# A change to a kernel

A Trainium2 kernel in raw Bass. Each change is traced through the code before it is run; then its result is given, and at the end why.

## The inputs

The reference program's inputs, by name, type and shape:

~~~text
x: float32 [4, 512, 128]
ctx_1024: float32 [4, 32, 128]
mask_BxSxS2_bf1: bool [4, 512, 32]
mask_BxS2_bf1: bool [4, 32]
mask_BxS2_ff1: float32 [4, 32]
L0_xattn_qkv_w: float32 [384, 128]
L0_xattn_qkv_b: float32 [384]
L0_xattn_sa_out_w: float32 [128, 128]
L0_xattn_sa_out_b: float32 [128]
L0_xattn_in_proj_w: float32 [384, 128]
L0_xattn_in_proj_b: float32 [384]
L0_xattn_mha_out_w: float32 [128, 128]
L0_xattn_mha_out_b: float32 [128]
L0_xattn_lin1_w: float32 [512, 128]
L0_xattn_lin1_b: float32 [512]
L0_xattn_lin2_w: float32 [128, 512]
L0_xattn_lin2_b: float32 [128]
L0_xattn_ln1_g: float32 [128]
L0_xattn_ln1_b: float32 [128]
L0_xattn_ln2_g: float32 [128]
L0_xattn_ln2_b: float32 [128]
L0_xattn_ln3_g: float32 [128]
L0_xattn_ln3_b: float32 [128]
L0_ffn_w_switch: float32 [128, 8]
L0_ffn_b_switch: float32 [8]
L0_ffn_w1: float32 [8, 128, 512]
L0_ffn_b1: float32 [8, 512]
L0_ffn_w2: float32 [8, 512, 128]
L0_ffn_b2: float32 [8, 128]
L1_xattn_Wq: float32 [128, 128]
L1_xattn_Wkv: float32 [128, 256]
L1_xattn_Wo: float32 [128, 128]
L1_ffn_slot_query: float32 [1, 16, 128]
L1_ffn_d_Wq: float32 [128, 128]
L1_ffn_d_Wk: float32 [128, 128]
L1_ffn_d_Wv: float32 [128, 128]
L1_ffn_d_Wo: float32 [128, 128]
L1_ffn_d_bq: float32 [128]
L1_ffn_d_bk: float32 [128]
L1_ffn_d_bv: float32 [128]
L1_ffn_d_bo: float32 [128]
L1_ffn_c_Wq: float32 [128, 128]
L1_ffn_c_Wk: float32 [128, 128]
L1_ffn_c_Wv: float32 [128, 128]
L1_ffn_c_Wo: float32 [128, 128]
L1_ffn_c_bq: float32 [128]
L1_ffn_c_bk: float32 [128]
L1_ffn_c_bv: float32 [128]
L1_ffn_c_bo: float32 [128]
L1_ffn_e_ln_g: float32 [16, 128]
L1_ffn_e_ln_b: float32 [16, 128]
L1_ffn_e_W1: float32 [16, 128, 512]
L1_ffn_e_b1: float32 [16, 512]
L1_ffn_e_Wg: float32 [16, 128, 512]
L1_ffn_e_bg: float32 [16, 512]
L1_ffn_e_W2: float32 [16, 512, 128]
L1_ffn_e_b2: float32 [16, 128]
L2_xattn_Wq: float32 [64, 128]
L2_xattn_Wk: float32 [64, 128]
L2_xattn_Wv: float32 [64, 128]
L2_xattn_Wout: float32 [128, 64]
L2_ffn_w_g: float32 [128, 8]
L2_ffn_c_fc: float32 [8, 128, 512]
L2_ffn_c_proj: float32 [8, 512, 128]
L3_xattn_wq: float32 [128, 128]
L3_xattn_bq: float32 [128]
L3_xattn_wk: float32 [128, 128]
L3_xattn_bk: float32 [128]
L3_xattn_wv: float32 [128, 128]
L3_xattn_bv: float32 [128]
L3_xattn_wo: float32 [128, 128]
L3_xattn_bo: float32 [128]
L3_ffn_router_w: float32 [8, 128]
L3_ffn_w1: float32 [8, 128, 256]
L3_ffn_b1: float32 [8, 256]
L3_ffn_w2: float32 [8, 256, 128]
L3_ffn_b2: float32 [8, 128]
~~~

## The kernel

This version passes the check below. Parts that the changes do not touch are left out, as marked.

~~~python
from contextlib import ExitStack
import numpy as np
import concourse.bass as bass
from concourse import mybir
ALU = mybir.AluOpType
ACT = mybir.ActivationFunctionType
AX = mybir.AxisListType
F32 = mybir.dt.float32
BF16 = mybir.dt.bfloat16
F32R = mybir.dt.float32r
U8 = mybir.dt.uint8
U32 = mybir.dt.uint32
P = 128
B = 4
S = 512
D = 128
NK = 32
C = S // P
E = 8
# ... lines 20 to 78 left out
BUSY = 14
# ... lines 80 to 92 left out
def turns(k, t):
    return sum(len(tiles_of(i)) for i in range(k)) + sum(i <= t for i in tiles_of(k))
def wavefront(make, seq, late=None, rising=None):
# ... lines 96 to 178 left out
def build(nc, ins, out):
    ctx = ExitStack()
    with ctx:
        def sb(name, shape, dt=F32):
            return ctx.enter_context(nc.sbuf_tensor(name, shape, dt))
# ... lines 184 to 186 left out
        def sem(name):
            return ctx.enter_context(nc.semaphore(name))
# ... lines 189 to 195 left out
        xT = sb("xT", [P, B, S])
        qTR = under("qTR", [P, B, S])
# ... lines 198 to 215 left out
        moe_w = sb("moe_w", [P, E, 1024])
# ... lines 217 to 231 left out
        kr = under("kr", [P, NL0])
        kr_w = sb("kr_w", [P, NL0])
# ... lines 234 to 246 left out
        rz = sb("rz", [P, S])
        ring_flat = ring[:, :, :].rearrange("p a b -> p (a b)")
        w3 = moe_w[:, 0:E // 2, :].rearrange("p a (c n) -> p (a c) n", c=2)
        w1_high = {"m2": ring_r[:, :, :].rearrange("p a b -> p (a b)")[:, 0:E * 512].rearrange("p (e n) -> p e n", e=E),
                   "m3": moe_r[:, E // 2:E // 2 + E // 4, :].rearrange("p a (c n) -> p (a c) n", c=4)}
        w1_low = {"m2": moe_r[:, :, 0:512],
                  "m3": moe_r[:, 0:E // 2, :].rearrange("p a (c n) -> p (a c) n", c=2)[:, :, 0:256]}
        VB["L3"] = ring_flat[:, E * 512:E * 512 + B * D].rearrange("p (b w) -> p b w", b=B)
        KB["L3"] = r.rearrange("p (b c) d -> p b (c d)", b=B)
# ... lines 256 to 265 left out
        kf_t = xT[:, 0, 0:2 * B * NK]
# ... lines 267 to 272 left out
        lg = sb("lg", [P, B * C, E])
        lg2 = sb("lg2", [P, B * C, E])
        ga = sb("ga", [P, B * C, E])
# ... lines 276 to 281 stand in the diff
        gm = sb("gm", [P, B * C])
        gs = sb("gs", [P, B * C])
        gate = sb("gate", [P, B * C, E])
        slot = sb("slot", [P, 2 * B * C])
        have = sb("have", [P, 2 * B * C])
# ... lines 287 to 319 left out
        hid = flat[:, 2570:7690].rearrange("p (g f n) -> p g f n", g=2, f=4)
# ... lines 321 to 324 left out
        tok_d = {"m2": nc.dram_tensor("tok2", (E * CAP2, D + 1), F32, kind="Internal").ap()}
        res_d = {"m0": nc.dram_tensor("res0", (B * S, D), F32, kind="Internal").ap(),
                 "m2": nc.dram_tensor("res2", (2 * B * S, D), F32, kind="Internal").ap()}
        ps = [ctx.enter_context(nc.psum_tensor(f"ps{i}", [P, 512], F32)) for i in range(8)]
# ... lines 329 to 345 left out
        gy_mm, gy_sb = sem("gy_mm"), sem("gy_sb")
# ... lines 347 to 355 left out
        tok_ready, turned, xT_ready = sem("tok_ready"), sem("turned"), sem("xT_ready")
# ... lines 357 to 366 left out
        h_mm, h_act, y_mm, y_used = sem("h_mm"), sem("h_act"), sem("y_mm"), sem("y_used")
        lg_mm, oh_ready, cum_mm = sem("lg_mm"), sem("oh_ready"), sem("cum_mm")
        gate_e, gate_ep, gate_ready, gT_mm, gT_sb, gb_mm = (sem(n) for n in ("gate_e", "gate_ep", "gate_ready", "gT_mm", "gT_sb", "gb_mm"))
        centred = sem("centred")
        dq_mm, qblk_ready, dv_mm, dv_sb, da_mm, att_ready = (
            sem(n) for n in ("dq_mm", "qblk_ready", "dv_mm", "dv_sb", "da_mm", "att_ready"))
# ... lines 373 to 379 stand in the diff
        def W(name):
            return sq[:, slice(*SQ_AT[name])]
        def V(name, i=0, n=None):
# ... lines 383 to 388 left out
        ident = K("ident")
        def bc(ap, shape, axes):
            for i in axes:
                ap = ap.unsqueeze(i)
            return ap.to_broadcast(shape)
        units0 = {"m0": 0, "whole": 4 * E, "m2": 4 * E + C * (B - 1)}
        done0 = {"m0": 0, "whole": E, "m2": E + B - 1}
        cols = lambda c: slice(P * c, P * c + P)
        KV = {"L0": 0, "CB": 1, "L3": 2}
# ... lines 398 to 405 left out
        def slot_unit(j):
# ... lines 407 to 409 left out
            if i < 2 * RING:
                return moe_w[:, :, :].rearrange("p a b -> p (a b)")[:, 1536 * (i - RING):1536 * (i - RING + 1)][:, at]
            if i == 2 * RING:
                return kv[:, at]
            return kr_w[:, at] if j % 3 < 2 else rz[:, :]
        EY_ALL = 2 * SE // 3 + QK
        PLACED = {"m0": dict(cap=CAP0, eg=2, ranks=1, whole=0), "m2": dict(cap=CAP2, eg=1, ranks=2, whole=1)}
        for a in PLACED.values():
            a["nb"] = a["cap"] // P
            a["n"] = E - a["whole"]
# ... lines 420 to 424 left out
        done0["last"] = done0["m2"] + PLACED["m2"]["n"] * PLACED["m2"]["nb"]
# ... lines 426 to 429 left out
        def moe_load(sp, name, w, F, done):
            for e in range(E):
# ... lines 432 to 443 stand in the diff
        @block.sync
        def _(sp):
# ... lines 446 to 453 left out
            moe_load(sp, "m0", moe_w, 512, ld_m0)
            sp.wait_ge(zeroed, 1)
            for name, a in PLACED.items():
# ... lines 457 to 479 left out
            def rows_away():
                for t in range(B):
                    sp.wait_ge(tok_ready, 4 * told(ROW_TURN) + t + 1)
                    sp.wait_ge(tok_act, 4 * ROW_SCALE + t + 1)
                    sp.dma_start(row_d[t * S:(t + 1) * S, :].rearrange("(c p) d -> p c d", p=P), xn[:, C * t:C * t + C, :]).then_inc(rows_eb_out, 16)
            def placed_traffic(name, k):
# ... lines 486 to 489 left out
                for g in range(a["groups"] if name == "m2" else 0):
                    if g >= 2:
                        sp.wait_ge(gT_s, g0 + g - 1)
                    rows = slice((a["whole"] + g) * a["gb"] * P, (a["whole"] + g + 1) * a["gb"] * P)
                    sp.dma_start(xg[:, g % 2, 0:a["gb"] * (D + 1)].rearrange("p (b d) -> p b d", d=D + 1),
                                 tok_d[name][rows, :].rearrange("(p b) d -> p b d", p=P)).then_inc(g_ld[g % 2], 16)
                for i in range(2):
                    sp.wait_ge(gy_st[i], stores(name, (a["n"] + 1 - i) // 2))
                for t in range(B):
                    if name == "m0":
                        sp.dma_start(yg0[:, C * t:C * t + C, :], res_d[name][t * S:(t + 1) * S, :].rearrange("(c p) d -> p c d", p=P)).then_inc(back[t], 16)
                    else:
                        sp.dma_start(yg[:, t, :, :, :].rearrange("p k c d -> p (k c) d"),
                                     res_d[name][2 * t * S:2 * (t + 1) * S, :].rearrange("(p a) d -> p a d", p=P)).then_inc(back[t], 16)
# ... lines 504 to 518 left out
            sp.wait_ge(gy_mm, done0["last"] + 1)
# ... lines 520 to 525 left out
        def _(pe):
# ... lines 527 to 532 left out
            def turn(src, width, affine, fold):
# ... lines 534 to 561 left out
            def project(name):
# ... lines 563 to 565 left out
                width = w.shape[1]
                def stage(t):
                    pe.wait_ge(xT_ready, turns(k, t))
                    mm(ps[2 * t + 1][0:width, :], w, xT[:, t, :], start=True, stop=True).then_inc(proj_mm, 1)
                return stage
            def out_tokens(name):
                w = wout[name]
                width = w.shape[0]
                k = n["turn"] - 1
                tok = told(k)
                def stage(t):
                    if t not in tiles_of(k):
                        pe.wait_ge(tok_ready, 4 * tok + t + 1)
                    else:
                        pe.wait_ge(xT_ready, turns(k, t))
# ... lines 581 to 586 left out
            def up(f):
                k, blk = n["turn"] - 1, n["blk"]
                n["blk"] += 1
                def stage(t):
                    if f == 0:
                        pe.wait_ge(xT_ready, turns(k, t))
# ... lines 593 to 595 left out
                    mm(ps[2 * t + 1 - f % 2][:, :], W("L0l1")[:, cols(f)], xT[:, t, :], start=True, stop=True).then_inc(blk_mm[t], 1)
# ... lines 597 to 639 left out
            def prob(name, g0):
# ... lines 641 to 644 left out
                rows = PD // a["G"]
# ... lines 646 to 659 left out
            def mix(name):
# ... lines 661 to 687 left out
            def fscore(name):
                k, R = n["turn"] - 1, ATT[name]["R"]
                n["smax"] += 1
                def stage(t):
                    pe.wait_ge(xT_ready, turns(k, t))
# ... lines 693 to 700 left out
            def fout(name):
                k = n["turn"] - 1
                def stage(t):
                    pe.wait_ge(xT_ready, turns(k, t))
# ... lines 705 to 712 left out
            def router(name):
                k = n["turn"] - 1
                n["normed"] += name == "wr2"
                def stage(t):
                    pe.wait_ge(xT_ready, turns(k, t))
# ... lines 718 to 723 left out
            def values():
                k = n["turn"] - 1
                def stage(t):
                    pe.wait_ge(xT_ready, turns(k, t))
# ... lines 728 to 807 left out
            make = dict(sum=sum_fetched, turn=turn, project=project, fuse=fuse, keys=keys, out=out_tokens, up=up, down=down, score=score, maxima=maxima, prob=prob,
                        mix=mix, fscore=fscore, fsoft=fsoft, fout=fout, router=router, values=values, dscore=dscore, dturn=dturn,
                        daverage=daverage, count=count, invert=invert, scale=scale)
            def prepare(name, keys):
# ... lines 812 to 815 left out
                kb_, vb_ = (0, 1) if name == "L3" else (6, 7)
# ... lines 817 to 824 left out
                if name == "L3":
                    pe.wait_ge(k_sb, k + 1)
                    pe.wait_ge(v_sb, k + 1)
            def fold_weights():
# ... lines 829 to 837 left out
                mm(ps[5][:, P:P + E], rz[:, 0:P], W("wr2"), start=True, stop=True).then_inc(f_mm, 1)
            def fold_values():
                for b in range(B):
                    mm(ps[3][:, cols(b)], vf_t["L1"][:, b, :, :, :].rearrange("p c h k -> p (c h k)"), W("L1o"), start=True, stop=True)
                for b in range(B):
                    last = mm(ps[4][:, cols(b)], vf_t["L2"][:, b, :, :].rearrange("p c k -> p (c k)"), wout2[:, :], start=True, stop=True)
# ... lines 844 to 852 stand in the diff
                    last = mm(o[:, (c + 1) * E:], ones[:, :], bc(oh[:, nb + c, :], [P, nb - 1 - c, E], [1]),
                              start=False, stop=c == nb - 2)
                last.then_inc(cum_mm, 1)
            def keep_busy(bank, times):
                for _ in range(times):
                    mm(bank[:, :], ones[:, :], bc(tri[:, :], [P, C, P], [1]), start=True, stop=True)
            def product(o, high, low, x_high_, x_low_):
                mm(o, high, x_high_, start=True, stop=False)
                mm(o, high, x_low_, start=False, stop=False)
# ... lines 862 to 903 stand in the diff
                    fold_weights()
                if name == "m2":
                    whole_expert(loaded)
                    pe.wait_ge(idx_ready, 2 * B + 1)
# ... lines 908 to 919 stand in the diff
                    else:
                        pe.wait_ge(r_ld[g], 16 * gb)
                    if g >= 1:
                        pe.wait_ge(gT_s, g0 + g)
                    for b in range(gb):
                        last = nc.tensor.transpose(ps[b // 4][:, cols(b % 4)], xg[:, g % 2, b * (D + 1):b * (D + 1) + D] if name == "m2" else xg0[:, g * gb + b, :], ident)
                    last.then_inc(gT_m, 1)
                    n["g"] += 1
                def hidden(i, between=None):
                    g, e = i // eg, i + a["whole"]
                    pe.wait_ge(gT_s, g0 + g + 1)
                    at = (i % eg) * a["cap"]
                    if name == "m0" and i == 0:
                        pe.wait_ge(qblk_ready, 1)
                    for f in range(4):
                        if name == "m0" and i == 0 and f == 3:
                            pe.wait_ge(f_sb, 2)
                        if name == "m2" and i == 0 and f == 2:
                            turn_group(1)
                        for j in range(a["pieces"]):
                            u = n["h"] - h0
                            if u >= 4:
                                pe.wait_ge(h_act, n["h"] - 3)
                            tokens = slice(at + j * N, at + (j + 1) * N)
                            if name == "m2":
                                high, low = w1_high[name][:, e, cols(f)], w1_low[name][:, e, cols(f)]
                                product(ps[2 + u % 4][:, 0:N], high, low, xg_high[:, g % 2, tokens], xg_low[:, g % 2, tokens])
                            else:
                                mm(ps[2 + u % 4][:, 0:N], moe_w[:, e, cols(f)], xgT[:, g % 2, tokens],
                                   start=True, stop=True).then_inc(h_mm, 1)
                            n["h"] += 1
                        if between:
                            between(f)
                    if i % eg == eg - 1 and g + 2 < a["groups"]:
                        turn_group(g + 2)
                    return n["h"]
                def results(i, units, blocks=range(nb)):
                    e = i + a["whole"]
                    pe.wait_ge(h_act, units)
                    for b in blocks:
# ... lines 960 to 965 stand in the diff
                                      start=f == 0, stop=f == 3 and bias is None)
                        if bias is not None:
                            last = mm(o, ident[0:E, e:e + 1].to_broadcast([E, P]), bias[:, :], start=False, stop=True)
                        last.then_inc(gy_mm, 1)
                turn_group(0)
                units = hidden(0)
# ... lines 972 to 974 left out
                for i in range(early):
                    nxt = hidden(i + 1) if i + 1 < a["n"] else None
                    results(i, units)
                    units = nxt
                if name == "m0":
                    fold_values()
                else:
                    between = lambda f: results(early, units, (range(0, 2), range(2, 4), range(4, nb), ())[f])
                    results(early + 1, hidden(early + 1, between))
            def mix_product(e, t, f, bank):
                product(bank, w1_high["m3"][:, e, cols(f)], w1_low["m3"][:, e, cols(f)], qTR[:, t, :], xnR[:, t, :])
                n["h"] += 1
            mix_units = []
            def first():
                def stage(t):
# ... lines 990 to 996 stand in the diff
                return stage
            make["first"] = first
            def mixture(w, F, loaded, bias):
                FC = F // P
                units = list(mix_units)
                def hidden(i):
                    e, t = divmod(i, B)
                    for f in range(FC):
                        pe.wait_ge(h_act, n["h"] - 5)
                        mix_product(e, t, f, ps[(i * FC + f) % 6][:, :])
                    return n["h"]
                def outputs(i):
                    pe.wait_ge(h_act, units[i])
                    if i >= B:
                        pe.wait_ge(y_used, B + i - 1)
                    elif i >= 2:
# ... lines 1013 to 1019 left out
                def gates_turned():
                    pe.wait_ge(gate_ready, 1)
                    pe.wait_ge(y_used, 3)
                    nc.tensor.transpose(ps[6][:, 0:P], gate[:, :, :].rearrange("p a b -> p (a b)"), ident).then_inc(gT_mm, 1)
# ... lines 1024 to 1034 left out
                pe.wait_ge(h_act, units[B - 1])
# ... lines 1036 to 1045 left out
            def slot_experts():
# ... lines 1047 to 1053 left out
                nc.tensor.transpose(ps[2][:, 0:P], hrow, ident).then_inc(slot_mm, 1)
# ... lines 1055 to 1084 left out
                nc.tensor.transpose(ps[7][:, 0:P], orow[:, :], ident).then_inc(slot_mm, 1)
# ... lines 1086 to 1089 left out
            pe.wait_ge(gy_st[1], stores("m0", PLACED["m0"]["n"] // 2))
            keep_busy(ps[2], BUSY - 4)
# ... lines 1092 to 1094 left out
            placed("m2", 1, ld_m2, None, ["L3"])
            whole_expert(ld_m2, True)
            keep_busy(ps[2], BUSY_RETURN)
# ... lines 1098 to 1100 left out
        def _(act):
            A = nc.scalar.activation
            n = dict(turn=0, proj=0, blk=0, h=0, moe=0, norm=0, scale=0, smax=0)
            def turn(src, width, affine, fold):
                k = n["turn"]
                n["turn"] += 1
                def stage(t):
                    if t not in tiles_of(k):
                        return
                    act.wait_ge(turned, turns(k, t))
                    if affine:
                        A(xT[:, t, :], ps[2 * t][:, :], ACT.Identity, bias=V("b" + affine), scale=V("g" + affine)).then_inc(xT_ready, 1)
                    elif src == "soft":
# ... lines 1114 to 1120 stand in the diff
                            A(qTR[:, t, :], ps[2 * t][:, :], ACT.Identity).then_inc(x_high, 1)
                return stage
            def project(name):
# ... lines 1124 to 1126 left out
                def stage(t):
                    act.wait_ge(proj_mm, 4 * k + t + 1)
                    A(qT[:, t, :], ps[2 * t + 1][:, :], ACT.Identity, bias=V(bias) if bias else 0.0).then_inc(proj_ready, 1)
                    if name in ("L0q", "CBq", "L3q"):
                        A(qR[:, t, :], ps[2 * t + 1][:, :], ACT.Identity,
                          bias=V(bias) if bias else 0.0).then_inc(qR_ready, 1)
                return stage
            def prob(name, g0):
# ... lines 1135 to 1138 left out
                def stage(t):
                    if name == "L3":
                        act.wait_ge(set_up, 3)
                    bias = m3c[:, t:t + 1] if name == "L3" else 0.0
                    for g in range(g0, g0 + m):
                        act.wait_ge(blk_mm[t], blk + g - g0 + 1)
                        A(big[0:RB, g, t, :], ps[2 * t + 1 - g % 2][0:RB, :], ACT.Exp, bias=bias, scale=a["scale"]).then_inc(blk_sb[t], 1)
# ... lines 1146 to 1159 left out
            def up(f):
                blk = n["blk"]
                n["blk"] += 1
                def stage(t):
                    act.wait_ge(blk_mm[t], blk + 1)
                    A(big[:, f, t, :], ps[2 * t + 1 - f % 2][:, :], ACT.Relu, bias=V("L0bl1", f)).then_inc(blk_sb[t], 1)
# ... lines 1166 to 1174 left out
            def dturn():
                def stage(t):
                    for g in range(2):
                        act.wait_ge(dp_mm[t], g + 1)
                        A(big[:, 2 + g, t, :], ps[2 * t + 1 - g][:, :], ACT.Identity).then_inc(dp_sb[t], 1)
# ... lines 1180 to 1196 left out
            def round_keys(name):
                a = ATT[name]
                if name == "CB":
                    for t in range(B):
                        act.wait_ge(kb_ready, B * KV[name] + t + 1)
                        A(KR[name][0:a["PD"], t, :], KB[name][0:a["PD"], t, :], ACT.Identity).then_inc(kr_ready, 1)
                    return
                act.wait_ge(kb_ready, B * KV[name] + B)
                A(KR[name][0:a["PD"], :, :], KB[name][0:a["PD"], :, :], ACT.Identity).then_inc(kr_ready, B)
# ... lines 1206 to 1212 left out
            def chances():
                act.wait_ge(gate_e, n["moe"] + 1)
                A(ga[:, :, :], ga[:, :, :], ACT.Exp).then_inc(gate_ep, 1)
                n["moe"] += 1
            def whole_expert(fn, tiles):
                for t in tiles:
                    if t == B - 1:
                        act.wait_ge(gy_mm, done0["last"] - PLACED["m2"]["nb"])
                    elif t >= 2:
                        act.wait_ge(gy_mm, done0["whole"] + t - 1)
                    for f in range(4):
                        act.wait_ge(h_mm, n["h"] + 1)
                        A(hid[:, t % 2, f, 0:S], ps[2 + f][:, :], fn).then_inc(h_act, 1)
                        n["h"] += 1
            def placed(name, k, fn, bias):
                a = PLACED[name]
                for i in range(a["n"]):
# ... lines 1230 to 1232 left out
                    if i >= 2 or name == "m2":
                        act.wait_ge(gy_mm, done0[name] + (a["steps"] * (i - 1) if i else -1))
                    for f in range(4):
                        for j in range(a["pieces"]):
                            u = n["h"] - units0[name]
                            act.wait_ge(h_mm, n["h"] + 1)
                            A(hid[:, i % 2, f, j * a["N"]:(j + 1) * a["N"]], ps[2 + u % 4][:, 0:a["N"]], fn,
                              bias=V(bias, e * 4 + f) if bias else 0.0).then_inc(h_act, 1)
                            n["h"] += 1
            def mix_unit(e, t, f):
                act.wait_ge(h_mm, n["h"] + 1)
                bank = ps[2 * t + f] if e == 0 else ps[(2 * (e * B + t) + f) % 6]
                A(big[:, 2 * (e % 2) + f, t, :], bank[:, :], ACT.Gelu, bias=V("m3b1", 2 * e + f)).then_inc(h_act, 1)
# ... lines 1246 to 1252 left out
            def mixture():
                for i in range(B, E * B):
                    if i == LEAD + B - 1:
                        act.wait_ge(gT_mm, 1)
                        A(gateT, ps[6][:, 0:P], ACT.Identity).then_inc(gT_sb, 1)
# ... lines 1258 to 1274 left out
            A(eu, uu, ACT.Silu).then_inc(e_silu, 1)
            act.wait_ge(e_h, 2)
            A(eg, gg, ACT.Silu).then_inc(e_silu, 1)
# ... lines 1278 to 1287 left out
        def _(dve):
# ... lines 1289 to 1359 left out
            def turn(src, width, affine, fold):
# ... lines 1361 to 1363 left out
            def score(name, u):
# ... lines 1365 to 1368 left out
                def stage(t):
# ... lines 1370 to 1372 left out
                    v.tensor_reduce(mx[:, c0:c0 + cpu, 0:H], src, AX.X, ALU.max).then_inc(s_max[t], 1)
# ... lines 1374 to 1381 left out
            def fscore(name):
                n["smax"] += 1
                smax, H = n["smax"], ATT[name]["H"]
                def stage(t):
# ... lines 1386 to 1391 left out
                    v.tensor_tensor(soft(name, t), soft(name, t), bc(top, [P, C, H, NK], [3]), ALU.subtract).then_inc(s_max[t], 1)
# ... lines 1393 to 1403 left out
            def mix(name):
# ... lines 1405 to 1422 left out
                def stage(t):
# ... lines 1424 to 1431 left out
                    v.tensor_tensor(xT[:, t, :], ps[2 * t][:, :], rz[:, :], ALU.mult).then_inc(tok_ready, 1)
# ... lines 1433 to 1518 left out
            def prepared(name):
# ... lines 1520 to 1525 left out
                o, i_ = kts[0:a["PD"], 0:B * a["nk"]], ps[kb_][0:a["PD"], 0:B * a["nk"]]
                b = {"L0": "L0bk", "L3": "L3bk", "CB": "CBbk"}.get(name)
                if b:
                    v.tensor_scalar(o, i_, V(b), None, ALU.add).then_inc(k_sb, 1)
                else:
                    v.tensor_copy(o, i_).then_inc(k_sb, 1)
                dve.wait_ge(v_mm, k + 1)
                RB, PD = a["RB"], a["PD"]
                o = vr[0:RB, :, 0:PD]
                i_ = ps[vb_][0:RB, 0:B * PD].rearrange("p (b d) -> p b d", b=B)
                b = {"L0": "L0mvb", "L3": "L3vb", "CB": "CBvb"}.get(name)
                if b:
                    v.tensor_tensor(o, i_, bc(ROW(b)[0:RB, :], [RB, B, PD], [1]), ALU.add).then_inc(v_sb, 1)
                else:
                    v.tensor_copy(o, i_).then_inc(v_sb, 1)
            def fuse():
                def stage(t):
                    if t == 0:
                        dve.wait_ge(fuse_mm, 1)
                        v.tensor_tensor(W("L0v"), ps[7][:, 0:D], ident, ALU.add).then_inc(fused, 1)
# ... lines 1546 to 1561 left out
                        v.tensor_copy(ones[:, :], K("ones"))
                return stage
            def up(f):
                if f != 1:
                    return None
                def stage(t):
                    if t == 0:
# ... lines 1569 to 1574 left out
                        v.tensor_tensor(both, both, bc(gm[:, 0:2], [P, 2, D], [2]), ALU.subtract).then_inc(centred, 1)
                return stage
            make = dict(count=count, stats=stats, scale=scale, turn=turn, score=score, maxima=maxima, fscore=fscore, fsoft=fsoft, router=router,
                        up=up, values=values, dscore=dscore, dnorm=normed, daverage=daverage, mix=mix, fuse=fuse, keys=keys, heads=heads)
# ... lines 1579 to 1608 left out
            def set_masks():
                dve.wait_ge(ld_s, 16 * (6 + 4))
                for i_ in range(2):
                    v.tensor_scalar(madd_t[:, :, 2 * i_:2 * i_ + 2, :],
                                    mask_tok[:, :, :].rearrange("p (t j i) k -> p t i j k", j=2, i=2)[:, :, i_, :, :], -1.0, BIG, ALU.add, ALU.mult)
                v.tensor_scalar(madd2[:, :, :], mask2[:, :, :], -1.0, BIG, ALU.add, ALU.mult)
                v.tensor_scalar(m3c[:, :], mask3c[:, :], -1.0, 1e4, ALU.add, ALU.mult)
                v.tensor_copy(row0_r[:, :], ident[:, 0:1])
                v.tensor_scalar(m3r[:, :, :], mask3[:, :, :], -1.0, 1e4 / ATT["L3"]["scale"], ALU.add, ALU.mult).then_inc(set_up, 1)
            def second_largest(normed=True):
                v.scalar_tensor_tensor(out=lg2[:, :, :], in0=oh[:, 0:nb, :], scalar=-BIG, in1=lg[:, :, :],
                                       op0=ALU.mult, op1=ALU.add)
                i = v.tensor_tensor(ga[:, :, :], lg[:, :, :], bc(gm[:, :], [P, nb, E], [2]), ALU.subtract)
                n["two"] += 1
                if normed:
# ... lines 1624 to 1637 stand in the diff
                g0 = 0 if name == "m0" else PLACED["m0"]["groups"]
                def group(g):
                    dve.wait_ge(gT_m, g0 + g + 1)
                    if g >= 2:
                        dve.wait_ge(h_mm, units0[name] + 4 * a["pieces"] * eg * (g - 1))
                    for j in range(0, gb_, 4):
                        m = min(4, gb_ - j)
                        piece = slice(j * P, (j + m) * P)
                        if name == "m2":
                            link(v.tensor_copy(xg_high[:, g % 2, piece], ps[j // 4][:, 0:m * P]))
                            v.tensor_tensor(xg_low[:, g % 2, piece], ps[j // 4][:, 0:m * P], xg_high[:, g % 2, piece].bitcast(F32),
                                            ALU.subtract)
                        else:
                            i = v.tensor_copy(xgT[:, g % 2, piece], ps[j // 4][:, 0:m * P])
                    if name == "m2":
                        number = xg[:, g % 2, 0:gb_ * (D + 1)].rearrange("p (b d) -> p b d", d=D + 1)[:, :, D]
                        at = 40 + (a["whole"] + g) * gb_
# ... lines 1655 to 1658 left out
                group(1)
                for i_ in range(a["n"]):
                    g = i_ // eg
# ... lines 1662 to 1670 stand in the diff
                    if name == "m0":
                        for c in range(2 * i_, 2 * i_ + 2):
                            i = v.scalar_tensor_tensor(out=x[:, c, :], in0=xn[:, c, :], scalar=drop[:, c:c + 1], in1=x[:, c, :],
                                                       op0=ALU.mult, op1=ALU.add)
                        link(i)
                    if i_ >= 2 or k:
                        dve.wait_ge(gy_st[i_ % 2], stores(name, i_ // 2))
                    for b in range(nb_):
                        q = i_ * nb_ + b
                        dve.wait_ge(gy_mm, done0[name] + q + 1)
                        v.tensor_copy(ysb[:, i_ % 2, cols(b)], ps[6 + q % 2][:, cols(0)]).then_inc(gy_sb, 1)
# ... lines 1682 to 1721 left out
            link(v.tensor_scalar(hrow, orow[:, :], mv[:, 0, 0:1], rstd[:, 0:1], ALU.subtract, ALU.mult))
# ... lines 1723 to 1741 left out
            dve.wait_ge(slot_mm, 5)
            v.tensor_copy(oT[:, :, :].rearrange("p b (k j) -> p b k j", j=4),
                          slot_cols(ps[7][:, 0:P], "b k j")[:, :, 0:QK, :]).then_inc(slot_rows, 1)
# ... lines 1745 to 1758 stand in the diff
            places(ps[1][:, E:(nb + 1) * E].rearrange("p (c e) -> p c e", e=E), slice(nb, 2 * nb), CAP2, "base2")
            link(v.tensor_tensor(lg2[:, :, :], lg2[:, :, :], ga[:, :, :], ALU.mult))
            link(v.tensor_reduce(gs[:, :], lg2[:, :, :], AX.X, ALU.add))
            link(v.reciprocal(gs[:, :], gs[:, :]))
            link(v.tensor_tensor(lg2[:, :, :], lg2[:, :, :], bc(gs[:, :], [P, nb, E], [2]), ALU.mult))
            for k in range(2):
                kk = slice(nb * k, nb * (k + 1))
# ... lines 1766 to 1777 stand in the diff
            for c in range(nb - C, nb):
                i = v.scalar_tensor_tensor(out=x[:, c, :], in0=whole_y[:, c, :], scalar=have[:, c:c + 1], in1=x[:, c, :],
                                           op0=ALU.mult, op1=ALU.add)
            link(i)
            v.tensor_tensor(b2_blocks, bc(b2m3[:, :], [P, C, D], [1]), bc(K("chunk"), [P, C, D], [2]), ALU.mult)
            wavefront(make, SEQ3, "mix")
            dve.wait_ge(lg_read, B)
            first_largest(lg[:, :, :], oh[:, 0:nb, :], slice(0, nb))
# ... lines 1786 to 1788 left out
            first_largest(lg2[:, :, :], oh[:, nb:2 * nb, :], slice(0, nb))
            dve.wait_ge(oh_ready, 2 * B + 3)
            link(v.tensor_tensor(lg2[:, :, :], oh[:, 0:nb, :], oh[:, nb:2 * nb, :], ALU.add))
            dve.wait_ge(gate_ep, 2)
            link(v.tensor_reduce(gs[:, :], ga[:, :, :], AX.X, ALU.add))
# ... lines 1794 to 1796 left out
            link(v.tensor_reduce(gs[:, :], lg2[:, :, :], AX.X, ALU.add))
# ... lines 1798 to 1806 left out
        def _(pool):
# ... lines 1808 to 1815 left out
            def rstd_of(rows, t, width, done):
                tt = slice(C * t, C * t + width)
                link(g_.tensor_scalar(rstd[0:rows, tt], mv[0:rows, tt, 1], EPS, None, ALU.add))
                g_.tensor_tensor(rstd[0:rows, tt], rstd[0:rows, tt], half[0:rows, 0:width], ALU.pow).then_inc(done, 1)
# ... lines 1820 to 1836 left out
            def turn(src, width, affine, fold):
# ... lines 1838 to 1860 left out
            def up(f):
# ... lines 1862 to 1869 left out
            def maxima(name):
                if name not in ("CB", "L3"):
                    return None
                mix, w, width, loaded = ("m2", moe_w, 512, ld_m2) if name == "CB" else ("m3", w3, 256, ld_m3)
                def stage(t):
                    if t == 0:
# ... lines 1876 to 1882 stand in the diff
                g_.tensor_tensor(w1_low[mix][:, e, :], w[:, e, 0:width], w1_high[mix][:, e, :].bitcast(F32),
                                 ALU.subtract).then_inc(split, 1)
            def fscore(name):
                if name != "L2":
                    return None
                return lambda t: split_expert("m2", moe_w, 512, E // 2 + t)
            def router(name):
                n["scale"] += name == "wr2"
# ... lines 1891 to 1897 stand in the diff
                def stage(t):
                    pool.wait_ge(oh_ready, t + 1)
                    tt = slice(C * t, C * t + C)
                    g_.tensor_tensor(named[:, tt, :, :], bc(oh[:, tt, :], [P, C, 2, E], [2]),
# ... lines 1902 to 1904 left out
            def gather():
                pool.wait_ge(rows_ready, 1)
                pool.wait_ge(rows_eb_out, 16 * B)
                for e in range(E):
                    g_.indirect_dma_start(out=xg0[:, e, :], out_offset=None, in_=row_d,
                                          in_offset=bass.IndirectOffsetOnAxis(ap=rows_at[:, e:e + 1], axis=0), bounds_check=B * S - 1,
# ... lines 1911 to 1913 left out
            def send(name, j):
                g_.indirect_dma_start(out=tok_d[name], out_offset=bass.IndirectOffsetOnAxis(ap=to_slot[:, j:j + 1], axis=0),
                                      in_=xs[:, j % (B * C), :], in_offset=None, bounds_check=E * PLACED[name]["cap"] - 1,
# ... lines 1917 to 1981 left out
            def deliver(name, seen):
                a = PLACED[name]
                for i in range(a["n"]):
                    for b in range(a["nb"]):
                        pool.wait_ge(gy_sb, done0[name] + i * a["nb"] + b + 1)
# ... lines 1987 to 2001 left out
            pool.wait_ge(turned, turns(TURNS_TO_SLOTS - 1, B - 1))
# ... lines 2003 to 2020 left out
def kernel(**inputs):
# ... lines 2022 to 2051 left out
    rows = {
# ... lines 2053 to 2085 left out
~~~

## The check

Each version is built for the chip and then run in the instruction-level simulator with its race detector on. The run must end, and the outputs must be finite and agree with the reference within bounds. A version can fail by a data race, a semaphore race, a deadlock, NaN or inf, wrong values, a read of memory that it has not written, or a refusal by the build. The simulator fills memory that was never written with NaN and refuses most reads of bytes that still belong to an earlier tile.

## Change 1, to the kernel above

~~~diff
--- before.py
+++ after.py
@@ -276,6 +276,7 @@
         gb = sb("gb", [P, 2 * B * C, E])
         gt = sb("gt", [P, B * C, E])
         oh = sb("oh", [P, 2 * B * C, E], BF16)
+        oh_sum = sb("oh_sum", [P, E], BF16)
         tri = sb("tri", [P, P], BF16)
         ones = sb("ones", [P, P], BF16)
         negmean = sb("negmean", [P, B * C])
@@ -373,7 +374,8 @@
         dmax, dnorm, dp_mm, dp_sb = (tile_sems(n) for n in ("dmax", "dnorm", "dp_mm", "dp_sb"))
         nm_ready, tok_act = sem("nm_ready"), sem("tok_act")
         kb_ready, kr_ready, b3_in, split = sem("kb_ready"), sem("kr_ready"), sem("b3_in"), sem("split")
-        x_high, x_low, low_ready = sem("x_high"), sem("x_low"), sem("low_ready")
+        x_high, x_low = sem("x_high"), sem("x_low")
+        whole_tok, whole_added = sem("whole_tok"), sem("whole_added")
         o_var, o_rstd = sem("o_var"), sem("o_rstd")
         slot_mm, slot_rows, slot_zero, e_h, e_silu, ey_use = (
             sem(n) for n in ("slot_mm", "slot_rows", "slot_zero", "e_h", "e_silu", "ey_use"))
@@ -432,12 +434,11 @@
                 sp.dma_start(w[:, e, 0:F], ins[name + "w1"][e]).then_inc(done, 16)
                 sp.dma_start(w[:, e, F:2 * F].rearrange("p (c n) -> p c n", n=D),
                              ins[name + "w2"][e].rearrange("(c p) n -> p c n", p=P)).then_inc(done, 16)
-        whole_low = kr[:, :].rearrange("p (a n) -> p a n", a=2)
         whole_y = xn
         def diagonal(j):
             if j < 24:
                 return ring_flat[:, E * 512 + B * D + P * j:E * 512 + B * D + P * (j + 1)]
-            return xT[:, B - 1, P * (j - 24):P * (j - 23)] if j < 28 else rz[:, P * (j - 28):P * (j - 27)]
+            return kr_w[:, P * (j - 20):P * (j - 19)] if j < 28 else rz[:, P * (j - 28):P * (j - 27)]
         def stores(name, experts):
             before = 0 if name == "m0" else 16 * PLACED["m0"]["nb"] * E // 2
             return before + 16 * PLACED[name]["nb"] * experts
@@ -844,9 +845,8 @@
                 last.then_inc(f_mm, 1)
             def count_second():
                 nb = B * C
-                for c in range(nb):
-                    mm(ps[1][:, 0:(nb + 1) * E], ones[:, :], bc(oh[:, c, :], [P, nb + 1, E], [1]), start=c == 0, stop=False)
                 pe.wait_ge(oh_ready, 2 * B + 1)
+                mm(ps[1][:, 0:(nb + 1) * E], ones[:, :], bc(oh_sum[:, :], [P, nb + 1, E], [1]), start=True, stop=False)
                 o = ps[1][:, E:(nb + 1) * E]
                 mm(o, tri[:, :], oh[:, nb:2 * nb, :].rearrange("p a b -> p (a b)"), start=False, stop=False)
                 for c in range(nb - 1):
@@ -862,42 +862,58 @@
                 mm(o, low, x_high_, start=False, stop=True).then_inc(h_mm, 1)
             def whole_expert(loaded, late=False):
                 pe.wait_ge(loaded, 32 * E)
-                pe.wait_ge(split, 8)
-                pe.wait_ge(x_high, B)
+                rows = n["turn"] - 1
                 def hidden(t):
-                    pe.wait_ge(low_ready, t + 1)
+                    if not late:
+                        pe.wait_ge(xT_ready, turns(rows, t))
                     for f in range(4):
                         if t >= 1:
                             pe.wait_ge(h_act, n["h"] - 3)
-                        product(ps[2 + f][:, :], w1_high["m2"][:, 0, cols(f)], w1_low["m2"][:, 0, cols(f)],
-                                qTR[:, t, :], whole_low[:, t % 2, :])
+                        elif f % 2:
+                            pe.wait_ge(xT_ready, turns(rows, (f + 1) // 2))
+                        mm(ps[2 + f][:, :], moe_w[:, 0, cols(f)], xT[:, t, :], start=True, stop=True).then_inc(h_mm, 1)
                         n["h"] += 1
                     return n["h"]
-                def results(t, units):
+                def results_by_dim(t, units):
                     pe.wait_ge(h_act, units)
-                    if t == B - 1:
-                        pe.wait_ge(gy_sb, done0["last"] - 1)
-                    elif t >= 2:
+                    if t == 1:
+                        pe.wait_ge(xT_ready, turns(rows, B - 1))
+                    if t >= 2:
                         pe.wait_ge(gy_sb, done0["whole"] + t - 1)
+                    for f in range(4):
+                        last = mm(ps[6 + t % 2][:, :], moe_w[:, 0, 512 + P * f:512 + P * f + P], hid[:, t % 2, f, 0:S],
+                                  start=f == 0, stop=f == 3)
+                    last.then_inc(gy_mm, 1)
+                def results_by_token(t, units):
+                    pe.wait_ge(h_act, units)
+                    pe.wait_ge(gy_sb, done0["last"] - 1)
                     for c in range(C):
                         for f in range(4):
                             last = mm(ps[6 + t % 2][:, cols(c)], hid[:, t % 2, f, cols(c)], moe_w[:, 0, 512 + P * f:512 + P * f + P],
                                       start=f == 0, stop=f == 3)
                     last.then_inc(gy_mm, 1)
                 if late:
-                    results(B - 1, hidden(B - 1))
+                    results_by_token(B - 1, hidden(B - 1))
                     return
                 units = hidden(0)
                 for t in range(B - 1):
                     nxt = hidden(t + 1) if t + 2 < B else None
-                    results(t, units)
+                    results_by_dim(t, units)
                     units = nxt
+            def whole_turned():
+                for t in range(B - 1):
+                    pe.wait_ge(gy_sb, done0["whole"] + min(t + 2, B - 1))
+                    if t >= 2:
+                        pe.wait_ge(whole_added, t - 1)
+                    for c in range(C):
+                        last = nc.tensor.transpose(ps[7 - t % 2][:, cols(c)], whole_y[:, C * t + c, :], ident)
+                    last.then_inc(whole_tok, 1)
             def placed(name, k, loaded, bias, prepares):
                 a = PLACED[name]
                 nb, gb, eg, N = a["nb"], a["gb"], a["eg"], a["N"]
                 if name == "m2":
                     pe.wait_ge(idx_ready, 2 * B)
-                    pe.wait_ge(x_high, 1)
+                    pe.wait_ge(xT_ready, turns(n["turn"] - 1, 0))
                     count_second()
                 if name == "m0":
                     mm(ps[2][:, 0:SLOTS], W("Dq"), V("sqT", 0, SLOTS), start=True, stop=True).then_inc(dq_mm, 1)
@@ -908,12 +924,13 @@
                 for att in prepares:
                     prepare(att, keys_in)
                 if name == "m2":
+                    whole_turned()
                     pe.wait_ge(sent, SENT)
-                    keep_busy(ps[7], BUSY // 2 + 2)
+                    keep_busy(ps[2], BUSY // 2 + 2)
                 g0, h0 = n["g"], n["h"]
                 pe.wait_ge(loaded, 32 * E)
                 if name == "m2":
-                    pe.wait_ge(split, 8)
+                    pe.wait_ge(split, PLACED["m2"]["n"])
                 def turn_group(g):
                     if name == "m2":
                         pe.wait_ge(g_ld[g % 2], 16 * (g // 2 + 1))
@@ -960,6 +977,8 @@
                         q = i * nb + b
                         if q >= 2 or name == "m2":
                             pe.wait_ge(gy_sb, done0[name] + q - 1)
+                        if q < 2 and name == "m2":
+                            pe.wait_ge(whole_added, B - 1)
                         o = ps[6 + q % 2][:, cols(0)]
                         for f in range(4):
                             last = mm(o, hid[:, i % 2, f, cols(b)], moe_w[:, e, 512 + P * f:512 + P * f + P],
@@ -990,7 +1009,7 @@
                     pe.wait_ge(x_low, t + 1)
                     pe.wait_ge(lg_read, t + 1)
                     if t == 0:
-                        pe.wait_ge(split, 16)
+                        pe.wait_ge(split, PLACED["m2"]["n"] + E)
                     for f in range(2):
                         mix_product(0, t, f, ps[2 * t + f][:, :])
                     mix_units.append(n["h"])
@@ -1114,7 +1133,6 @@
                         A(big[:, 0, t, 256:256 + P * width], ps[2 * t][:, 0:P * width], ACT.Identity).then_inc(xT_ready, 1)
                     elif src == "xs":
                         A(xT[:, t, :], ps[2 * t + 1][:, :], ACT.Identity).then_inc(xT_ready, 1)
-                        A(qTR[:, t, :], ps[2 * t + 1][:, :], ACT.Identity).then_inc(x_high, 1)
                     else:
                         A(xT[:, t, :], ps[2 * t][:, :], ACT.Identity).then_inc(xT_ready, 1)
                         if k == LAST_TURN:
@@ -1624,14 +1642,15 @@
                     i.then_inc(gate_e, 1)
                 else:
                     link(i)
-            def whole_low_of(t):
-                dve.wait_ge(x_high, t + 1)
-                if t >= 2:
-                    dve.wait_ge(h_mm, units0["whole"] + C * (t - 1))
-                v.tensor_tensor(whole_low[:, t % 2, :], xT[:, t, :], qTR[:, t, :].bitcast(F32), ALU.subtract).then_inc(low_ready, 1)
             def whole_out(t):
                 dve.wait_ge(gy_mm, done0["last"] + 1 if t == B - 1 else done0["whole"] + t + 1)
                 v.tensor_copy(whole_y[:, chunks(t), :], ps[6 + t % 2][:, :].rearrange("p (c d) -> p c d", c=C)).then_inc(gy_sb, 1)
+            def whole_add(t):
+                dve.wait_ge(whole_tok, t + 1)
+                for c in range(C * t, C * t + C):
+                    i = v.scalar_tensor_tensor(out=x[:, c, :], in0=ps[7 - t % 2][:, cols(c - C * t)], scalar=have[:, c:c + 1], in1=x[:, c, :],
+                                               op0=ALU.mult, op1=ALU.add)
+                i.then_inc(whole_added, 1)
             def evacuate(name, k):
                 a = PLACED[name]
                 nb_, gb_, eg = a["nb"], a["gb"], a["eg"]
@@ -1662,9 +1681,6 @@
                     if i_ % eg == eg - 1 and g + 2 < a["groups"]:
                         group(g + 2)
                     if name == "m2":
-                        for c in range((nb - C) * i_ // a["n"], (nb - C) * (i_ + 1) // a["n"]):
-                            i = v.scalar_tensor_tensor(out=x[:, c, :], in0=whole_y[:, c, :], scalar=have[:, c:c + 1], in1=x[:, c, :],
-                                                       op0=ALU.mult, op1=ALU.add)
                         for j in range(2 * nb * i_ // a["n"], 2 * nb * (i_ + 1) // a["n"]):
                             i = v.tensor_scalar(diagonal(j), ident, wgt[:, j:j + 1], None, ALU.mult)
                         link(i)
@@ -1745,14 +1761,15 @@
             prepared("CB")
             wavefront(make, SEQ2, "mix", CHOICE)
             second_largest(False)
+            with_sum = oh[:, 0:nb, :].rearrange("p c e -> p e c")
+            with nc.allow_low_precision(reason="whole numbers up to 16"):
+                v.tensor_reduce(oh_sum[:, :], with_sum, AX.X, ALU.add)
             first_largest(lg2[:, :, :], oh[:, nb:2 * nb, :], slice(0, nb))
             for t in range(B):
                 dve.wait_ge(rstd_ready[t], n["norm"])
             v.tensor_tensor(ga[:, :, :], ga[:, :, :], bc(rstd[:, :], [P, nb, E], [2]), ALU.mult).then_inc(gate_e, 1)
             dve.wait_ge(oh_ready, 2 * B + 1)
             link(v.tensor_tensor(lg2[:, :, :], oh[:, 0:nb, :], oh[:, nb:2 * nb, :], ALU.add))
-            whole_low_of(0)
-            whole_low_of(1)
             dve.wait_ge(gate_ep, 1)
             dve.wait_ge(cum_mm, 2 * B + 1)
             v.tensor_copy(first_n[:, :], ps[1][:, 0:E])
@@ -1766,12 +1783,12 @@
                 link(v.tensor_tensor(gb[:, kk, :], gb[:, kk, :], lg2[:, :, :], ALU.mult))
             link(v.tensor_reduce(wgt[:, :], gb[:, :, :], AX.X, ALU.add))
             link(v.tensor_tensor(have[:, 0:nb], gb[:, 0:nb, 0], gb[:, nb:2 * nb, 0], ALU.add))
-            whole_low_of(2)
-            whole_out(0)
-            whole_low_of(3)
-            for t in range(1, B - 1):
+            for t in range(B - 1):
                 whole_out(t)
             prepared("L3")
+            for t in range(B - 1):
+                whole_add(t)
+            dve.wait_ge(whole_added, B - 1)
             evacuate("m2", 1)
             whole_out(B - 1)
             dve.wait_ge(gy_sb, done0["last"] + 1)
@@ -1876,7 +1893,8 @@
                         pool.wait_ge(loaded, 32 * E)
                     if name == "L3" or t < 2:
                         for e in (2 * t, 2 * t + 1):
-                            split_expert(mix, w, width, e)
+                            if name == "L3" or e >= PLACED["m2"]["whole"]:
+                                split_expert(mix, w, width, e)
                 return stage
             def split_expert(mix, w, width, e):
                 link(g_.tensor_copy(w1_high[mix][:, e, :], w[:, e, 0:width]))
@@ -1891,7 +1909,7 @@
                 if name != "wr3":
                     return None
                 def stage(t):
-                    pool.wait_ge(x_high, B + t + 1)
+                    pool.wait_ge(x_high, t + 1)
                     g_.tensor_tensor(xnR[:, t, :], xT[:, t, :], qTR[:, t, :].bitcast(F32), ALU.subtract).then_inc(x_low, 1)
                 return stage
             def count(name):
~~~

### Trace

1. Hunks in order.
 - New SBUF tile `oh_sum` [128, 8] BF16.
 - `low_ready` goes; `whole_tok` and `whole_added` come.
 - `whole_low` (in `kr`) goes; `diagonal(24..27)` moves from `xT[:, 3]` to `kr_w`.
 - `count_second` uses one matmul on `oh_sum` in ps[1].
 - `whole_expert` multiplies `moe_w[:, 0]` by `xT` in F32. Tiles 0..2 give dim-by-token results in ps[6]/ps[7], tile 3 token-by-dim.
 - New `whole_turned` transposes into ps[7], ps[6], ps[7]. `keep_busy` moves to ps[2]. `split` thresholds become 7 and 15.
 - `results` waits on `whole_added`. ACT's "xs" turn drops its `qTR` copy and `x_high`.
 - DVE drops `whole_low_of`, adds `whole_add` and the reduce, and drops the adds in `evacuate`.
 - Pool skips the expert-0 split and waits `x_high` t+1.

2. `oh_sum`. Does the sum equal the old loop? `with_sum` is [P, 8, 16], and reduction over X gives [P, 8]. Entries reach at most 16, exact in BF16, and the call stands in `allow_low_precision`. Sixteen accumulated products become one, broadcast 17 times: 17*8 = 136 columns, one bank, `start=True`. The later products cover columns 8..135 with `start=False`, as before.

3. Who orders `oh_sum` for the reader? The reduce has no increment of its own, but it precedes `first_largest(lg2...)` on DVE. The Trainium skill's VectorE page makes that queue strict FIFO, and the next operation starts only after the pipe drains. PE now does `pe.wait_ge(oh_ready, 2 * B + 1)` ahead of the matmul. DVE's own read of `oh` follows `second_largest`, which already read `oh[:, 0:nb, :]` and whose False branch ends in `link(i)`. Ordered.

4. ps[1] in `count_second`: "xs" reads `ps[2 * t + 1]`, so ps[1] belongs to tile 0. `pe.wait_ge(xT_ready, turns(n["turn"] - 1, 0))` replaces `x_high` 1, and the ACT copy carrying `xT_ready` is now the only reader there. Closed.

5. `whole_expert` hidden(0). Banks 2, 3, 4, 5 for f = 0..3. The "xs" sources of tiles 1 and 2 are ps[3] and ps[5]: f=1 waits turn 1, f=3 waits turn 2. ps[7] (tile 3) is first written by results t=1, which waits `turns(rows, 3)`. Even banks hold results such as mix's ps[2t], read by DVE; `oh_ready` 9 comes after all of SEQ2's DVE stages. Operands are `moe_w` F32 and `xT` F32, matching dtypes, 512 columns, one bank.

6. Does `moe_w[:, 0, 0:512]` hold the unsplit weights? `w1_low["m2"]` is `moe_r[:, :, 0:512]`, whose declaration is left out; if it shares those bytes, an expert-0 split would overwrite them. Pool now skips e=0 for CB because `PLACED["m2"]["whole"]` is 1, and fscore handles 4..7. Increments: e=1,2,3 plus four = 7 = `PLACED["m2"]["n"]`; L3 adds 8, giving 15 = 7 + E. Placed experts use e = i + 1, so none reads the missing split. The counts agree.

7. Counts in `whole_expert`: each `mm` increments `h_mm` once, as `product` did; 3 tiles * 4 = 12 = C*(B-1), so `units0["m2"]` holds. `gy_mm` rises once per tile. ACT still waits `done0["whole"] + t - 1` at t=2 before reusing `hid[:, 0]`. PE results t=2 writes ps[6] after `gy_sb` whole+1, which is `whole_out(0)`. Tile 3 keeps its `last - 1` wait and bank 7.

8. Layout: lhsT `moe_w` [hidden, D] and rhs `hid` [hidden, 512] give [D, 512]. `whole_out` stores [D, c, 128 tokens] in `whole_y`; each transpose of a 128-column chunk gives [token, D]. `whole_add` scales by `have[:, c]` per token partition. Chunks 0..11 were the ones `evacuate` covered ((16-4)=12); tile 3 stays in its later loop. Same sums.

9. `whole_turned` banks. t=0 writes ps[7] after `gy_sb` whole+2: `whole_out(1)` has emptied it. t=1 writes ps[6] after whole+3: `whole_out(2)` done. t=2 writes ps[7] after `whole_added` 1, so `whole_add(0)` has read it. Source chunks are covered by the same `gy_sb` values. `results` q=0 and q=1 wait `whole_added` 3, so ps[6] and ps[7] are free of readers. `whole_add` has one PSUM tensor input, which VectorE allows.

10. Can PE and DVE lock? DVE: `whole_out` 0..2, `prepared("L3")`, `whole_add` 0..2, then `evacuate`. PE: whole expert, `prepare("L3")`, `whole_turned`, `turn_group(0)`. `prepare` waits for `k_sb` and `v_sb`, both from `prepared`, which precedes `whole_add`. Transpose t=2 waits for `whole_add(0)`, which needs only `whole_tok` 1. No cycle. `have` is written under `link` earlier, and the new `whole_added` wait on DVE orders `x` for what follows.

11. `keep_busy(ps[2], ...)`: could ACT still read ps[2]? `results_by_dim(2)` waited `h_act` for all 12 units, so no. The first m2 hidden unit follows on PE itself.

12. `xT` is now read late. Who overwrites tile 3 meanwhile? The old `diagonal` wrote `xT[:, 3]` in `evacuate`; that write is moved. SEQ3's DVE writes to `xT` come after `whole_out(3)`, which waits `gy_mm` last+1, after the late matmuls. Clean in the printed lines.

13. `kr_w` for j=24..27: columns P*4..P*8 = 512..1024. The removed view needed 2*512, so NL0 is 1024 and the range fits. Could a slot unit or rounded key live there? The sibling `rz` also holds slot units and was already used for j>=28. Old `whole_low[:, 1]` held `kr` 512..1024 through the late tile, so if the two share bytes they were idle during m2. `KB["L3"]` views `r` as four rows of c*d, about 2048 columns, more than `kr` could hold for L3. The remaining tables are left out.

14. `x_high` now counts only LAST_TURN increments, so Pool's B+t+1 becomes t+1. Removed `split`/`x_high` waits: PE's `idx_ready` and `oh_ready` waits stand ahead of the whole expert, and the split wait stands before the first split operand.

15. Forecast: every count balances and each bank reuse has a wait. The riskiest new access is the transpose of t=2 into ps[7] while DVE adds tile 0; `pe.wait_ge(whole_added, t - 1)` closes it. The residual doubt is `kr_w`, whose other users are partly left out. A pass is expected.

Verdict before the run: it passes the check (chance of passing: 85 in 100).

### Result

The version passed the check. It also gave the right result on a Trainium2 chip.

## Why change 1 passed

A near version failed with a data race:

~~~text
PsumBankConflict: PSUM bank conflict (core 0): DVE READ(ps7) and the earlier PE WRITE(ps7) both use PSUM bank 7, partitions 0-31, and nothing orders them: the earlier instruction is PE instruction #1034 and engine DVE is only synchronized with PE instructions through #1025.
Prior Instruction I-1649 :  PE Matmult out=[dt.float32@ps7_set:[[512, 128], [1, 512]]] in=[dt.bfloat16@tri_set:[[128, 128], [0, 4], [1, 128]], dt.bfloat16@ones_set:[[128, 128], [1, 128]]] start_tensor_calc=True stop_tensor_calc=True tile_size=(128, 128) tile_position=(0, 0) 
[cut]
~~~

From that version to this one:

~~~diff
--- before.py
+++ after.py
@@ -439,5 +439,5 @@
             if j < 24:
                 return ring_flat[:, E * 512 + B * D + P * j:E * 512 + B * D + P * (j + 1)]
-            return kr_w[:, P * (j - 24):P * (j - 23)] if j < 28 else rz[:, P * (j - 28):P * (j - 27)]
+            return kr_w[:, P * (j - 20):P * (j - 19)] if j < 28 else rz[:, P * (j - 28):P * (j - 27)]
         def stores(name, experts):
             before = 0 if name == "m0" else 16 * PLACED["m0"]["nb"] * E // 2
@@ -927,5 +927,5 @@
                     whole_turned()
                     pe.wait_ge(sent, SENT)
-                    keep_busy(ps[7], BUSY // 2 + 2)
+                    keep_busy(ps[2], BUSY // 2 + 2)
                 g0, h0 = n["g"], n["h"]
                 pe.wait_ge(loaded, 32 * E)
~~~

The easiest place to break is the last addition. `whole_turned` puts tile 2's transposes into `ps[7 - t % 2]`, bank 7, and `whole_add(2)` reads that bank on DVE after `whole_tok` 3. PE does not wait for that read before its next code: `pe.wait_ge(sent, SENT)`, then `keep_busy`. `keep_busy(ps[2], BUSY // 2 + 2)` keeps the filler off bank 7.

The near version filled `ps[7]`. Its message names a PE write with `tri` and `ones` operands, as in `keep_busy`, against a DVE read of `ps7`. BUSY // 2 + 2 is 9, and 1025 + 9 = 1034, so #1025 is likely the last transpose, #1034 the last filler, and the reader likely `whole_add(2)`. The PSUM page of the Trainium skill gives the rule: two engines on one bank and quadrant must be ordered.

Bank 2 is free because `results_by_dim(2, units)` has waited for all 12 `h_act` units, the ACT reads of banks 2 to 5. Later users of bank 7 wait for `whole_added` at B - 1.

In the kernel before the change `keep_busy(ps[7]` was safe: `prepare` waits for `k_sb`, which DVE raises in `prepared("L3")`, after `whole_out(1)` has read bank 7.

The trace in hindsight. The forecast was right. Step 11 closed the decisive place, bank 2 under `keep_busy`; step 9 closed the experts' reuse of banks 6 and 7. Step 15 named the transpose of tile 2 as riskiest; the near run shows that the filler after it was the place that broke. Step 3 is false in "VectorE page makes that queue strict FIFO, and the next operation starts only after the pipe drains": the TensorE and PSUM pages state the FIFO, and the VectorE page adds that a next operation that is not held starts earlier and that the drain is not a data-visibility fence. Step 6 leaned on the left-out declaration of `moe_r`, and step 13 on left-out lines (`under`, the value of `NL0` and other users of `kr_w`); the pass settles the `kr_w` doubt for this check, and the chip gave the right result too.

To carry over. When a change adds a late reader of a PSUM bank, check filler matmuls such as `keep_busy` that follow on the TensorE queue: they need a bank whose last reader a wait already covers.
